# A change to a kernel

A Trainium2 kernel in raw Bass. Each change is traced through the code before it is run; then its result is given, and at the end why.

## The inputs

From the reference program:

~~~python
kernel_name = 'mk_gnn_preln_d2_gnn_r8_6f7f41'
~~~

The reference program's inputs, by name, type and shape:

~~~text
x: float32 [6250, 96]
src: int32 [106250]
dst: int32 [106250]
edge_attr_4: float32 [106250, 4]
edge_weight: float32 [106250]
L0_gnn_W_node: float32 [96, 96]
L0_gnn_b_node: float32 [96]
L0_gnn_g_node: float32 [96]
L0_gnn_beta_node: float32 [96]
L0_gnn_W_edge: float32 [4, 96]
L0_gnn_b_edge: float32 [96]
L0_gnn_g_edge: float32 [96]
L0_gnn_beta_edge: float32 [96]
L0_gnn_W_msg: float32 [288, 96]
L0_gnn_b_msg: float32 [96]
L0_gnn_g_msg: float32 [96]
L0_gnn_beta_msg: float32 [96]
L1_gnn_W1: float32 [96, 96]
L1_gnn_b1: float32 [96]
L1_gnn_W2: float32 [96, 96]
L1_gnn_b2: float32 [96]
~~~

## The kernel

This version passes the check below. Parts that the changes do not touch are left out, as marked.

~~~python
import numpy as np
import concourse.bass as bass
from concourse import mybir
ALU = mybir.AluOpType
ACT = mybir.ActivationFunctionType
AX = mybir.AxisListType
F32 = mybir.dt.float32
BF16 = mybir.dt.bfloat16
I32 = mybir.dt.int32
ds = bass.ds
N, D, E, DE = 6250, 96, 106250, 4
EPS = 1e-5
P = 128
TQ, QC, RC = 4, 4, 4
QE = TQ * P
NCH = -(-E // (QE * QC * RC)) * RC
NQ = NCH * QC
# ... lines 18 to 23 stand in the diff
LASTV = E - (NQ - 1) * QE
QB = NQ // 2
NCOL = NT + TR
W = 64
ROUNDS = -(-N // W)
FAR = float(1 << 20)
CLIP = 200.0
NB, NPART = 50, 125
HB = 5
NIB = NB // (2 * HB)
HALVES = ((0, 3), (3, HB))
NPAD = N + W
NS = 3
KS = NS * NS * DE
CREDIT = QR
def nth(n):
    return n + 1 + CREDIT
class Kernel:
    pass
def allocate(nc, k):
# ... lines 44 to 50 left out
    k.zeros = sb("zeros", [W, NS * D], BF16)
# ... lines 52 to 54 left out
    k.tables = sb("tables", [NPART, NB, 2, D])
    k.gathered = sb("gathered", [P, TR, D])
    k.src_cols = sb("src_cols", [P, NCOL], I32)
    k.src_stage = sb("src_stage", [P, TR], I32)
    k.edge_cols = sb("edge_cols", [P, NT, 2])
    k.rel_cols = sb("rel_cols", [P, NQ, TQ])
# ... lines 61 to 73 left out
    k.w_edge_parts = sb("w_edge_parts", [DE, NS, D], BF16)
# ... lines 75 to 86 left out
    k.node_stats = sb("node_stats", [D, 2 * NIB * 2, 6])
# ... lines 88 to 91 left out
    ring = k.gathered[:, :, :].rearrange("p t d -> p (t d)")
    hT_at = TR * D - 2 * HB * NPART
    k.hT = ring[:, hT_at:].rearrange("p (a b c) -> p a b c", a=2, b=HB)
    k.h = ring[0:NPART, hT_at - 2 * HB * D:hT_at].rearrange("p (a b c) -> p a b c", a=2, b=HB)
# ... lines 96 to 98 left out
    k.edge_parts = work[:, FW:FW + NS * FW // 2].bitcast(BF16).rearrange("p (s w) -> p s w", s=NS)
    at = [0]
    def view(shape, dt=F32, parts=P):
        words = int(np.prod(shape)) // (1 if dt == F32 else 2)
        v = work[0:parts, at[0]:at[0] + words]
        at[0] += words
# ... lines 105 to 108 left out
    k.edgeT = view([2, QE])
    passes_at = at[0]
    k.drow = view([2, QC * QE], BF16)
    k.p2w = view([2 * QC, 2 * D], BF16)
    k.onehotT = view([2, QE], BF16)
    k.onehot = view([2, TQ, W])
    k.pre = view([2, TQ, D])
    k.msg = view([2, TQ, D + 2])
    k.msg_sq = view([2, TQ, D])
    k.edgeT_more = work[:, at[0] - 2 * QE:at[0]].rearrange("p (a e) -> p a e", a=2)
    at[0] = passes_at
    k.p2_room = view([2, NB // XL * NS * D], BF16, NPART)
    at[0] = 0
    k.sumT = view([2, HB, NPART])
    k.nodeT = view([2, HB, NPART])
# ... lines 124 to 129 stand in the diff
    k.base_tab = nc.dram_tensor("base_tab", [2, QB], F32).ap()
def end_phase(nc, sems):
    nc.all_engine_barrier()
    for s in sems:
        nc.gpsimd.sem_clear(s)
    nc.all_engine_barrier()
def named(nc, k, *names):
    for n in names:
        if n not in k.sems:
            k.sems[n] = nc.alloc_semaphore(n)
    return [k.sems[n] for n in names]
def linker(eng, sem):
    n = [0]
    def link(ins):
        n[0] += 1
        ins.then_inc(sem, 1)
        eng.wait_ge(sem, n[0])
    return link
# ... lines 148 to 160 left out
def move_windows(nc, k, move):
    sems = named(nc, k, "move_link", "move_clipped", "move_stored")
    link_sem, clipped, stored = sems
    with nc.Block() as block:
        @block.vector
        def _(dve):
            link = linker(dve, link_sem)
# ... lines 168 to 176 left out
    end_phase(nc, sems)
def affine(dve, link, k, o, what):
# ... lines 179 to 182 left out
    link(dve.tensor_tensor(c[:, o + 5:o + 6], col(k, f"L0_gnn_beta_{what}"), c[:, o + 5:o + 6], ALU.subtract))
def layernorm_sums(dve, link, k):
# ... lines 185 to 189 left out
    link(dve.tensor_tensor(half, m0, m1, ALU.subtract))
# ... lines 191 to 195 left out
def tile_of(t, n):
    return t[:, ds(n, 1), :].rearrange("p a d -> p (a d)")
def half_turns(eng, step):
    with eng.Fori(0, NIB - 1) as it:
        for half in range(2):
            step(it * 2 + half, half, True)
    for half in range(2):
        step((NIB - 1) * 2 + half, half, False)
def normal_rows(act, k, g, half, turned, h_done):
    act.wait_ge(turned, nth(g - 2))
    for t in range(HB):
        n = g * HB + t
        ins = act.activation(k.h[:, half, t, :], tile_of(k.xs, n), ACT.Relu,
                             bias=k.shift[:, ds(n, 1)], scale=k.rstd[:, ds(n, 1)])
    ins.then_inc(h_done, 1)
def turn_rows(pe, k, bank, g, half, h_done, hT_done, turned):
    pe.wait_ge(h_done, nth(g))
    pe.wait_ge(hT_done, nth(g - 1))
    for i, (lo, hi) in enumerate(HALVES):
        for t in range(lo, hi):
            ins = pe.transpose(k.bank[bank + i][0:D, (t - lo) * NPART:(t - lo + 1) * NPART], k.h[:, half, t, :],
                               k.ident[0:NPART, 0:NPART])
    ins.then_inc(turned, 1)
def columns_out(dve, k, bank, g, half, turned, products_done, hT_done):
    dve.wait_ge(turned, nth(g))
    dve.wait_ge(products_done, nth(g - 2))
    for i, (lo, hi) in enumerate(HALVES):
        ins = dve.tensor_copy(k.hT[0:D, half, lo:hi, :].rearrange("p t n -> p (t n)"),
                              k.bank[bank + i][0:D, 0:(hi - lo) * NPART])
    ins.then_inc(hT_done, 1)
XL = 5
SB = 4
def first_phase(nc, k, a, ring):
    names = ("cleared", "consts_ready", "sums_cleared", "pool_link", "dve_link", "dst_landed", "src_landed",
             "edge_landed", "early_landed", "weights_landed", "base_ready", "base_stored", "base_back", "span_ready",
             "span_turned", "clipped", "rel_stored", "var_ready", "root_done", "norm_ready", "h_done", "turned",
# ... lines 232 to 238 stand in the diff
     span_turned, clipped, rel_stored, var_ready, root_done, norm_ready, h_done, turned,
# ... lines 240 to 250 stand in the diff
    room = k.gathered[:, :, :].rearrange("p t d -> p (t d)")
    dst_q = room[0:QB, 0:2 * QE].bitcast(I32).rearrange("p (b e) -> p b e", b=2)
    spans = room[0:QB, 2 * QE:4 * QE].rearrange("p (b e) -> p b e", b=2)
    dst_p = room[:, 4 * QE:4 * QE + NT].bitcast(I32)
    weight_p = room[:, 4 * QE + NT:4 * QE + 2 * NT]
    span_row = k.bank[5][0:1, 0:QB]
    tab = k.gather_tab.rearrange("(p b) d -> p b d", b=NB)
    p2 = k.p2_tab[0:N, :].rearrange("(p b) d -> p b d", b=NB)
    XB = NB // XL
    with nc.Block() as block:
        @block.sync
        def _(sp):
            sp.dma_start(dst_q, a["dst"].rearrange("(b q e) -> q b e", b=2, e=QE)).then_inc(dst_landed, 16)
            sp.dma_start(dst_p, a["dst_cols"]).then_inc(dst_landed, 16)
            sp.dma_start(weight_p, a["edge_weight"]).then_inc(dst_landed, 16)
# ... lines 266 to 268 left out
            for i in range(XL):
                sp.dma_start(k.xs[:, i * XB:(i + 1) * XB, :], xr[:, i * XB:(i + 1) * XB, :]).then_inc(x_landed[i], 16)
# ... lines 271 to 274 left out
            early += [(k.cols[:, i:i + 1], a[name].unsqueeze(1)) for i, name in enumerate(COLUMNS)]
            for dst, src in early:
                sp.dma_start(dst, src).then_inc(early_landed, 16)
            sp.dma_start(k.src_cols[:, :], a["src"]).then_inc(src_landed, 16)
# ... lines 279 to 286 left out
                    (k.w_gcn[0:D, 1, :], a["L1_gnn_W2"]), (k.p2_tab[N:NPAD, :], k.zeros[:, :])]
            late += [(k.b_gcn[:, i, :], a[name].unsqueeze(0).broadcast_to([NPART, D]))
                     for i, name in enumerate(("L1_gnn_b1", "L1_gnn_b2"))]
            for dst, src in late:
                sp.dma_start(dst, src).then_inc(weights_landed, 16)
            for i in range(NS):
                sp.wait_ge(edge_part, i + 1)
                rows = k.edge_tab[i * DE:(i + 1) * DE, :].rearrange("c (w f) -> (c w) f", f=FW)
                sp.dma_start(rows, k.edge_parts[:, i, :]).then_inc(parts_stored, 16)
                for j in range(NS):
                    r = (i * NS + j) * DE
                    sp.dma_start(k.w_edge_stack[r:r + DE, :], k.w_edge_parts[:, i, :]).then_inc(stack_ready, 16)
            with sp.Fori(0, NIB) as it:
                for half in range(2):
                    g = it * 2 + half
# ... lines 302 to 307 stand in the diff
            with sp.Fori(0, NI) as it:
                for c in range(CI):
                    sp.wait_ge(edge_mm, nth(it * QI + (c - 2) * QC + QC - 1))
                    load_stack(sp, k, c, it * CI + c).then_inc(landed[c], 16)
            for i in range(2):
                sp.wait_ge(p2_stored[i], 16 * len(range(i, XL, 2)))
            sp.wait_ge(weights_landed, 16 * len(late))
            sp.wait_ge(rel_stored, 16)
            message.sync(sp)
        @block.gpsimd
        def _(pool):
            link = linker(pool, pool_link)
            for t in (k.w12, k.w_node, k.w3, k.w3e):
                pool.memset(t[:, :], 0.0)
# ... lines 322 to 330 left out
            pool.tensor_copy(k.rel_cols[:, :, :].rearrange("p q j -> p (q j)"), dst_p).then_inc(cols_ready, 1)
            pool.tensor_copy(k.edge_cols[:, :, 1], weight_p).then_inc(cols_ready, 1)
            link(pool.iota(k.iota[:, :], [[1, W]], 0, 0, allow_small_or_imprecise_dtypes=True))
            for r in range(P // W):
                link(pool.iota(k.node_of_row[r * W:(r + 1) * W, :], [[0, 1]], 0, 1, allow_small_or_imprecise_dtypes=True))
            for t in (k.ones[:, :],):
                link(pool.memset(t, 1.0))
            for t in (k.sq_sum[:, :], k.aff_lhs[:, :, :], k.aff_node[:, :], k.nfT[D:P, :]):
                link(pool.memset(t, 0.0))
            link(pool.memset(k.nfT[D:D + 1, :], 1.0))
            link(pool.memset(k.aggT[:, :], 0.0))
            pool.sem_inc(sums_cleared, 1)
            for i in range(NS - 1):
                pool.wait_ge(edge_part, i + 1)
                pool.tensor_tensor(k.w_edge[:, :], k.w_edge[:, :], k.w_edge_parts[:, i, :], ALU.subtract)\
                    .then_inc(edge_rest, 1)
# ... lines 347 to 371 stand in the diff
                pe.sem_inc(s, CREDIT)
            pe.wait_ge(consts_ready, 1)
            pe.wait_ge(span_ready, 1)
            pe.transpose(span_row, k.span[:, 0:1], k.ident[0:QB, 0:QB]).then_inc(span_turned, 1)
            pe.wait_ge(early_landed, 16 * (3 + len(COLUMNS)))
            def turn(g, half):
                turn_rows(pe, k, 0, g, half, h_done, hT_done, turned)
            def products(g, half, more):
                if more or half == 0:
                    turn(g + 1, 1 - half)
                pe.wait_ge(hT_done, nth(g))
                pe.wait_ge(copied, nth(g - 1))
                for t in range(HB):
                    ins = pe.matmul(k.bank[2 + t // 2][0:NPART, (t % 2) * 2 * D:(t % 2 + 1) * 2 * D],
# ... lines 386 to 388 left out
                for i, (lo, hi) in enumerate(HALVES):
# ... lines 390 to 392 left out
            turn(0, 0)
            half_turns(pe, products)
            pe.sem_inc(edge_mm, CREDIT)
            pe.wait_ge(stack_ready, 16 * NS * NS)
            pe.wait_ge(hT_done, nth(2 * NIB - 1))
            pe.wait_ge(copied, nth(2 * NIB - 1))
            with pe.Fori(0, NI) as it:
                for q in range(QI):
                    n = it * QI + q
                    if q % QC == 0:
                        pe.wait_ge(landed[q // QC], it * 16 + 16)
                    pe.wait_ge(edge_act, nth(n - SB))
                    pe.matmul(k.bank[q % SB][0:D, :], k.w_edge_stack[:, :],
                              k.estack[:, q // QC, (q % QC) * QE:(q % QC + 1) * QE], start=True, stop=True)\
                      .then_inc(edge_mm, 1)
            pe.wait_ge(shift_ready, 1)
            pe.matmul(k.bank[2][:, 0:D], k.aff_lhs[:, 0, :], k.w3[0:D, :], start=True, stop=True).then_inc(shift_done, 1)
            pe.wait_ge(w3e_ready, 1)
            pe.wait_ge(flag_done, 1)
            pe.wait_ge(nf_done, nth(2 * NIB - 1))
# ... lines 413 to 420 stand in the diff
            edge_parts(k, act.copy, 0).then_inc(edge_part, 1)
            act.wait_ge(var_ready, 1)
            act.wait_ge(consts_ready, 1)
            act.activation(k.small[:, 3, :], k.small[:, 2, :], ACT.Sqrt, bias=k.eps[0:NPART, :]).then_inc(root_done, 1)
            act.wait_ge(norm_ready, 1)
            def copy_out(g, half, more):
                if more:
                    normal_rows(act, k, g + 2, half, turned, h_done)
                act.wait_ge(w12_done, nth(g))
                for b in range(-(-HB // 2)):
                    tiles = min(2, HB - 2 * b)
                    ins = act.copy(k.tables[:, ds(g * HB + 2 * b, tiles), :, :].rearrange("p a s d -> p (a s d)"),
                                   k.bank[2 + b][0:NPART, 0:tiles * 2 * D])
                ins.then_inc(copied, 1)
# ... lines 435 to 440 stand in the diff
                    n = it * QI + q
                    act.wait_ge(edge_mm, nth(n))
                    act.wait_ge(edge_stat, nth(n - SB))
                    act.activation(edge_buffer(k, q), k.bank[q % SB][0:D, :], ACT.Relu,
                                   bias=col(k, "L0_gnn_b_edge")).then_inc(edge_act, 1)
            act.wait_ge(edge_var, 1)
            act.activation(k.aff[:, 2:3], k.aff[:, 1:2], ACT.Sqrt, bias=k.eps[0:D, :]).then_inc(edge_root, 1)
            act.wait_ge(buffers_ready, 1)
            message.scalar(act)
        @block.vector
        def _(dve):
            link = linker(dve, dve_link)
            message.credit(dve)
            dve.memset(k.hT[D:P, :, :, :], 0.0).then_inc(hT_done, CREDIT)
# ... lines 455 to 458 left out
            link(dve.tensor_tensor(k.rel_rows[:, :, :], k.rel_rows[:, :, :],
                                   k.base_q[:, :].unsqueeze(2).broadcast_to([QB, 2, QE]), ALU.subtract))
# ... lines 461 to 463 left out
            for b in range(NB):
                if b % XB == 0:
                    dve.wait_ge(x_landed[b // XB], 16)
# ... lines 467 to 476 left out
            def nodes(g, half, more):
                if more or half == 0:
                    columns_out(dve, k, 0, g + 1, 1 - half, turned, products_done, hT_done)
                dve.wait_ge(products_done, nth(g))
                for i, (lo, hi) in enumerate(HALVES):
                    w = (hi - lo) * NPART
                    ins = dve.tensor_scalar(k.nfT[0:D, ds((g * HB + lo) * NPART, w)], k.bank[6 + i][0:D, 0:w],
                                            col(k, "L0_gnn_b_node"), 0.0, ALU.add, ALU.max)
                ins.then_inc(nf_done, 1)
                dve.wait_ge(nf_done, nth(g))
                for i, (lo, hi) in enumerate(HALVES):
                    dve.bn_stats(tile_of(k.node_stats, g * 2 + i),
                                 k.nfT[0:D, ds((g * HB + lo) * NPART, (hi - lo) * NPART)])
            columns_out(dve, k, 0, 0, 0, turned, products_done, hT_done)
# ... lines 491 to 496 stand in the diff
                                   k.base_all[:, :].unsqueeze(2).broadcast_to([P, NQ, TQ]), ALU.subtract))
            clip_windows(dve, link, k, clipped)
            dve.wait_ge(span_turned, 1)
            link(dve.tensor_reduce(k.span[0:1, 1:2], span_row, AX.X, ALU.max))
            link(dve.tensor_scalar(k.flag[:, :], k.span[0:1, 1:2], float(W), None, ALU.is_ge))
            dve.sem_inc(flag_done, 1)
            dve.wait_ge(parts_stored, 16 * NS)
            link(dve.memset(k.edgeT[D:P, :, :], 0.0))
            link(dve.memset(k.edgeT[D:D + 1, :, :], 1.0))
            dve.sem_inc(edge_stat, CREDIT)
            with dve.Fori(0, NI) as it:
                for q in range(QI):
                    n = it * QI + q
                    dve.wait_ge(edge_act, nth(n))
# ... lines 511 to 520 left out
            link(dve.tensor_copy(k.aff_lhs[:, 0, D:D + 1], k.aff[:, 5:6]))
            dve.sem_inc(shift_ready, 1)
            link(dve.tensor_scalar(k.w3e[0:D, :], k.w3[0:D, :], k.aff[:, 4:5], None, ALU.mult))
            dve.wait_ge(shift_done, 1)
            link(dve.tensor_tensor(k.w3e[D:D + 1, :], k.bank[2][D:D + 1, 0:D], k.b_msg_row[D:D + 1, :], ALU.add))
            dve.sem_inc(w3e_ready, 1)
            message.vector(dve)
    end_phase(nc, sems + x_landed + message.sems)
def load_stack(sp, k, room, chunk):
    return sp.dma_start(k.estack[:, room, :], k.edge_tab[:, ds(chunk * QC * QE, QC * QE)].unsqueeze(0)
                        .broadcast_to([NS, NS * DE, QC * QE]))
def edge_parts(k, copy, i):
    copy(k.w_edge_parts[:, i, :], k.w_edge[:, :])
    return copy(k.edge_parts[:, i, :], k.edge_raw)
def edge_buffer(k, q):
# ... lines 536 to 560 stand in the diff
    act.copy(k.src_stage[:, c * CT:(c + 1) * CT], k.src_cols[:, ds((it + 1) * TR + c * CT, CT)]).then_inc(staged, 1)
def window_bases(eng, k, it, c):
    return [eng.value_load(k.base_int[0:1, ds(it * QR + c * QC + q, 1)], min_val=0, max_val=N) for q in range(QC)]
class MessagePass:
    def __init__(self, nc, k, ring):
# ... lines 566 to 577 stand in the diff
            for c in range(RC):
                last = it * QR + (c - 2) * QC + QC - 1
                i = it * RC + c
                sp.wait_ge(self.edge_product, nth(last))
                load_stack(sp, k, c % 2, i).then_inc(self.est_landed[c % 2], 16)
# ... lines 583 to 588 stand in the diff
                    slot = (c % 2) * QC + q
                    sp.dma_start(k.p2w[0:W, slot, :], k.p2_tab[ds(bases[q], W), 0:2 * D]).then_inc(self.p2_landed[c % 2], 16)
                    sp.dma_start(k.p2w[W:P, slot, 0:D], k.p2_tab[ds(bases[q], W), 2 * D:3 * D])\
                      .then_inc(self.p2_landed[c % 2], 16)
    def tensor(self, pe):
        k, ring = self.k, self.ring
        for s in (self.edge_product, self.pre_done, self.seg_done):
            pe.sem_inc(s, CREDIT)
        def edge(it, q):
            if q % QC == 0:
                pe.wait_ge(self.est_landed[q // QC % 2], it * (16 * RC // 2) + 16 * (q // QC // 2 + 1))
            pe.wait_ge(self.edge_relu, nth(it * QR + q - 2))
            pe.matmul(k.bank[q % 2][0:D, :], k.w_edge_stack[:, :],
                      k.estack[:, q // QC % 2, (q % QC) * QE:(q % QC + 1) * QE], start=True, stop=True)\
              .then_inc(self.edge_product, 1)
        def message(it, q):
            n = it * QR + q
            c = q // QC
            if q % QC == 0:
                pe.wait_ge(self.p2_landed[c % 2], it * (32 * QC * RC // 2) + 32 * QC * (c // 2 + 1))
            pe.wait_ge(self.edge_relu, nth(n))
            pe.wait_ge(self.onehotT_done, nth(n))
            pe.wait_ge(self.add_done, nth(n - 2))
            slot = (c % 2) * QC + q % QC
            for j in range(TQ):
# ... lines 614 to 619 left out
        def sums(it, q):
            n = it * QR + q
            pe.wait_ge(self.square_done, nth(n))
            pe.wait_ge(self.onehot_done, nth(n))
            pe.wait_ge(self.sum_done, nth(n - 2))
            for j in range(TQ):
                pe.matmul(k.bank[4 + q % 2][0:D + 2, 0:W], k.msg[:, q % 2, j, 0:D + 2], k.onehot[:, q % 2, j, :],
                          start=(j == 0), stop=(j == TQ - 1))
            for j in range(TQ):
                ins = pe.matmul(k.bank[6 + q % 2][0:1, 0:D], k.msg[:, q % 2, j, D:D + 1],
                                k.msg_sq[:, q % 2, j, :], start=(j == 0), stop=(j == TQ - 1))
            ins.then_inc(self.seg_done, 1)
        with pe.Fori(0, NIT) as it:
            edge(it, 0)
            for q in range(QR):
                if q + 1 < QR:
                    edge(it, q + 1)
                message(it, q)
                if q >= 1:
# ... lines 639 to 645 stand in the diff
            act.sem_inc(s, CREDIT)
        def edge(it, q):
            n = it * QR + q
            act.wait_ge(self.edge_product, nth(n))
            act.wait_ge(self.pre_done, nth(n - 2))
            act.activation(k.edgeT[0:D, q % 2, :], k.bank[q % 2][0:D, :], ACT.Relu,
                           bias=col(k, "L0_gnn_b_edge")).then_inc(self.edge_relu, 1)
        with act.Fori(0, NIT) as it:
            edge(it, 0)
            for q in range(QR):
# ... lines 656 to 662 stand in the diff
                act.activation(k.msg[:, q % 2, :, 0:D], k.pre[:, q % 2, :, :], ACT.Relu).then_inc(self.relu_done, 1)
                act.wait_ge(self.relu_done, nth(n))
                act.activation(k.msg_sq[:, q % 2, :, :], k.msg[:, q % 2, :, 0:D], ACT.Square)\
                   .then_inc(self.square_done, 1)
    def credit(self, dve):
        for s in (self.add_done, self.onehotT_done, self.onehot_done, self.sum_done):
            dve.sem_inc(s, CREDIT)
    def vector(self, dve):
        k, ring = self.k, self.ring
        def onehots(it, q):
            n = it * QR + q
            c = q // QC
            if q % QC == 0:
                dve.wait_ge(self.rows_landed[c % 2], it * (16 * RC // 2) + 16 * (c // 2 + 1))
            dve.wait_ge(self.pre_done, nth(n - 2))
            dve.tensor_scalar(k.onehotT[:, q % 2, :], k.drow[:, c % 2, (q % QC) * QE:(q % QC + 1) * QE],
                              k.node_of_row[:, :], None, ALU.is_equal).then_inc(self.onehotT_done, 1)
            dve.wait_ge(self.seg_done, nth(n - 2))
            dve.tensor_copy(k.msg[:, q % 2, :, D:D + 2], k.edge_cols[:, ds(n * TQ, TQ), :])
            dve.tensor_tensor(k.onehot[:, q % 2, :, :], k.iota[:, :].unsqueeze(1).broadcast_to([P, TQ, W]),
                              k.rel_cols[:, ds(n, 1), :].rearrange("p a j -> p (a j)").unsqueeze(2)
                              .broadcast_to([P, TQ, W]), ALU.is_equal).then_inc(self.onehot_done, 1)
        def add_sums(it, q, base):
            n = it * QR + q
            dve.wait_ge(self.seg_done, nth(n))
            dve.wait_ge(self.sum_done, nth(n - 1))
            window = k.aggT[0:D + 2, ds(base, W)]
            dve.tensor_tensor(window, window, k.bank[4 + q % 2][0:D + 2, 0:W], ALU.add)
            dve.tensor_tensor(k.sq_sum[:, :], k.sq_sum[:, :], k.bank[6 + q % 2][0:1, 0:D], ALU.add)\
               .then_inc(self.sum_done, 1)
        with dve.Fori(0, NIT) as it:
            onehots(it, 0)
            for q in range(QR):
# ... lines 696 to 703 stand in the diff
                                  k.bank[2 + q % 2][:, 0:TQ * D].rearrange("p (j d) -> p j d", j=TQ), ALU.add)\
                   .then_inc(self.add_done, 1)
                if q >= 1:
                    if (q - 1) % QC == 0:
                        bases = window_bases(dve, k, it, (q - 1) // QC)
                    add_sums(it, q - 1, bases[(q - 1) % QC])
            add_sums(it, QR - 1, bases[QC - 1])
def message_pass(nc, k, ring):
    message = MessagePass(nc, k, ring)
    with nc.Block() as block:
        @block.gpsimd
        def _(pool):
            message.gpsimd(pool)
        @block.sync
        def _(sp):
            message.sync(sp)
        @block.tensor
        def _(pe):
            message.tensor(pe)
        @block.scalar
        def _(act):
            message.stage_first(act)
            message.scalar(act)
        @block.vector
        def _(dve):
            message.credit(dve)
            message.vector(dve)
    end_phase(nc, message.sems)
def gcn_pass(nc, k, ring):
    sems = named(nc, k, "staged", "turns", "onehot_done", "seg_done", "sum_done",
                 "pick_done")
    staged, turns, onehot_done, seg_done, sum_done, pick_done = sems
# ... lines 736 to 745 stand in the diff
        @block.tensor
        def _(pe):
            pe.sem_inc(seg_done, CREDIT)
            with pe.Fori(0, NIT) as it:
                for q in range(QR):
                    n = it * QR + q
                    if q % QC == 0:
                        pe.wait_ge(ring[q // QC], it * (16 * CT) + 16 * CT)
                    pe.wait_ge(onehot_done, nth(n))
                    pe.wait_ge(sum_done, nth(n - 2))
                    for j in range(TQ):
                        ins = pe.matmul(k.bank[q % 2][0:D, 0:W], k.gathered[:, q * TQ + j, :], k.onehot[:, q % 2, j, :],
                                        start=(j == 0), stop=(j == TQ - 1))
                    ins.then_inc(seg_done, 1)
        @block.vector
        def _(dve):
            for s in (sum_done, onehot_done, pick_done):
                dve.sem_inc(s, CREDIT)
            def weights(it, q):
                n = it * QR + q
                dve.wait_ge(seg_done, nth(n - 2))
                hot = k.onehot[:, q % 2, :, :]
                dve.tensor_tensor(hot, k.iota[:, :].unsqueeze(1).broadcast_to([P, TQ, W]),
                                  k.rel_cols[:, ds(n, 1), :].rearrange("p a j -> p (a j)").unsqueeze(2)
                                  .broadcast_to([P, TQ, W]), ALU.is_equal).then_inc(pick_done, 1)
                dve.wait_ge(pick_done, nth(n))
                dve.tensor_tensor(hot, hot, k.edge_cols[:, ds(n * TQ, TQ), 1:2].broadcast_to([P, TQ, W]), ALU.mult)\
                   .then_inc(onehot_done, 1)
            def add_sums(it, q, base):
                n = it * QR + q
                dve.wait_ge(seg_done, nth(n))
                dve.wait_ge(sum_done, nth(n - 1))
                window = k.aggT[0:D, ds(base, W)]
                dve.tensor_tensor(window, window, k.bank[q % 2][0:D, 0:W], ALU.add).then_inc(sum_done, 1)
            with dve.Fori(0, NIT) as it:
                weights(it, 0)
                for q in range(QR):
                    if q + 1 < QR:
# ... lines 784 to 787 left out
    end_phase(nc, sems)
def restart_ring(nc, ring):
    nc.all_engine_barrier()
    nc.gpsimd.dma_reset(range(ring[0].num, ring[-1].num + 1))
    for s in ring:
        nc.gpsimd.sem_clear(s)
    nc.all_engine_barrier()
def further_windows(nc, k, ring, run):
    wide = nc.values_load(k.flag[0:1, 0:1], min_val=0, max_val=1)
    with nc.If(wide > 0):
        with nc.Fori(1, ROUNDS):
            restart_ring(nc, ring)
            move_windows(nc, k, W)
            run(nc, k, ring)
        move_windows(nc, k, -W * (ROUNDS - 1))
def copy_sums(act, k, g, half, read, copied):
    by_tile = k.aggT[:, 0:N].rearrange("k (p b) -> k b p", b=NB)
    act.wait_ge(read, nth(g - 2))
    act.copy(k.sumT[:, half, :, :], by_tile[:, ds(g * HB, HB), :]).then_inc(copied, 1)
def clear_sums(pool, k, copied, cleared):
    pool.wait_ge(copied, nth(2 * NIB - 1))
    pool.memset(k.aggT[0:D, :], 0.0).then_inc(cleared, 1)
    pool.wait_ge(cleared, 1)
def between_phase(nc, k):
    sems = named(nc, k, "dve_link", "square_turned", "var_ready", "root_done", "maps_ready", "maps_done", "sum_product",
                 "added", "deg_ready", "deg_root", "sum_copied", "node_copied", "norm_ready", "cleared")
    (link_sem, square_turned, var_ready, root_done, maps_ready, maps_done, sum_product, added, deg_ready,
     deg_root, sum_copied, node_copied, norm_ready, cleared) = sems
    table = TableProduct(nc, k, 0)
    c = k.aff
    with nc.Block() as block:
# ... lines 819 to 822 left out
        def _(pe):
# ... lines 824 to 832 left out
            with pe.Fori(0, NIB) as it:
# ... lines 834 to 844 left out
            def step(g, half, more):
                if more or half == 0:
                    table.turn(pe, g + 1, 1 - half)
                table.products(pe, g, half)
            table.turn(pe, 0, 0)
            half_turns(pe, step)
        @block.scalar
        def _(act):
# ... lines 853 to 858 left out
            with act.Fori(0, NIB) as it:
                for half in range(2):
                    g = it * 2 + half
                    copy_sums(act, k, g, half, sum_product, sum_copied)
                    act.copy(k.nodeT[:, half, :, :].rearrange("p t n -> p (t n)"),
                             k.nfT[:, ds(g * HB * NPART, HB * NPART)]).then_inc(node_copied, 1)
# ... lines 865 to 869 left out
            with act.Fori(0, NIB) as it:
# ... lines 871 to 873 left out
        def _(dve):
            link = linker(dve, link_sem)
# ... lines 876 to 880 left out
            link(dve.scalar_tensor_tensor(c[:, 17:18], k.bank[0][0:D, 0:1], 1.0 / E, c[:, 22:23], ALU.mult, ALU.subtract))
# ... lines 882 to 896 left out
            with dve.Fori(0, NIB) as it:
                for half in range(2):
# ... lines 899 to 901 left out
                    xt = k.xs[:, ds(g * HB, HB), :]
                    dve.tensor_scalar(k.deg[:, 0:1, ds(g * HB, HB)].rearrange("p a t -> p t a"), got[:, :, D:D + 1],
# ... lines 904 to 908 left out
            dve.wait_ge(added, nth(2 * NIB - 1))
# ... lines 910 to 928 left out
    end_phase(nc, sems + table.sems)
class TableProduct:
    def __init__(self, nc, k, layer):
        self.k, self.layer = k, layer
        self.sems = named(nc, k, "t_h_done", "t_turned", "t_hT_done", "t_products_done", "t_scaled", "t_stored0",
                          "t_stored1")
        self.h_done, self.turned, self.hT_done, self.products_done, self.scaled, stored0, stored1 = self.sems
# ... lines 936 to 942 left out
    def turn(self, pe, g, half):
        turn_rows(pe, self.k, 4, g, half, self.h_done, self.hT_done, self.turned)
# ... lines 945 to 954 left out
    def scale(self, dve, g, half):
        k = self.k
        dve.wait_ge(self.products_done, nth(g))
        dve.tensor_tensor(k.tables[:, ds(g * HB, HB), 0, :],
                          k.bank[6 + half][0:NPART, 0:HB * D].rearrange("p (t d) -> p t d", t=HB),
                          by_node(k, g), ALU.mult).then_inc(self.scaled, 1)
    def sync(self, sp):
        k = self.k
        tab = k.gather_tab.rearrange("(p b) d -> p b d", b=NB)
        with sp.Fori(0, NIB) as it:
            for half in range(2):
                g = it * 2 + half
                sp.wait_ge(self.scaled, nth(g))
                sp.dma_start(tab[:, ds(g * HB, HB), :], k.tables[:, ds(g * HB, HB), 0, :])\
                    .then_inc(self.stored[half], 16)
        for s in self.stored:
            sp.wait_ge(s, NIB * 16)
def by_node(k, g):
    return k.dinv[:, ds(g * HB, HB)].unsqueeze(2).broadcast_to([NPART, HB, D])
def turn_sums(pe, k, g, half, copied, read, turned):
    pe.wait_ge(copied, nth(g))
# ... lines 976 to 979 left out
def mix_rows(dve, k, layer, g, half, turned, added, spread, mixed):
    u = k.mix_room[:, half, :, :]
    dve.wait_ge(turned, nth(g))
    dve.tensor_tensor(u, k.bank[half][0:NPART, 0:HB * D].rearrange("p (t d) -> p t d", t=HB),
                      k.tables[:, ds(g * HB, HB), 0, :], ALU.add).then_inc(added, 1)
# ... lines 985 to 989 left out
def second_table_phase(nc, k):
    sems = named(nc, k, "sum_copied", "sum_turned", "added", "spread", "mixed", "cleared")
    sum_copied, sum_turned, added, spread, mixed, cleared = sems
    table = TableProduct(nc, k, 1)
    with nc.Block() as block:
# ... lines 995 to 998 left out
        def _(pe):
            pe.sem_inc(sum_turned, CREDIT)
            table.credit_tensor(pe)
            def step(g, half, more):
                if more:
                    turn_sums(pe, k, g + 2, half, sum_copied, added, sum_turned)
                if more or half == 0:
                    table.turn(pe, g + 1, 1 - half)
# ... lines 1007 to 1009 left out
            table.turn(pe, 0, 0)
# ... lines 1011 to 1049 left out
    end_phase(nc, sems + table.sems)
def output_phase(nc, k, out):
    sems = named(nc, k, "sum_copied", "sum_turned", "added", "spread", "mixed", "out_done", "stored0", "stored1")
    sum_copied, sum_turned, added, spread, mixed, out_done, stored0, stored1 = sems
    stored = (stored0, stored1)
    rows = out.rearrange("(p b) d -> p b d", b=NB)
    with nc.Block() as block:
        @block.scalar
        def _(act):
            act.sem_inc(sum_copied, CREDIT)
            with act.Fori(0, NIB) as it:
# ... lines 1061 to 1063 left out
        def _(pe):
            pe.sem_inc(sum_turned, CREDIT)
            with pe.Fori(0, NIB) as it:
# ... lines 1067 to 1069 left out
        def _(dve):
            for s in (added, spread, mixed, out_done):
                dve.sem_inc(s, CREDIT)
            with dve.Fori(0, NIB) as it:
                for half in range(2):
                    g = it * 2 + half
                    dve.wait_ge(out_done, nth(g - 2))
                    mix_rows(dve, k, 1, g, half, sum_turned, added, spread, mixed)
                    dve.wait_ge(mixed, nth(g))
                    xt = k.xs[:, ds(g * HB, HB), :]
                    dve.scalar_tensor_tensor(xt, k.mix_room[:, half, :, :], 0.0, xt, ALU.max, ALU.add)\
                       .then_inc(out_done, 1)
        @block.sync
        def _(sp):
            with sp.Fori(0, NIB) as it:
                for half in range(2):
                    g = it * 2 + half
                    sp.wait_ge(out_done, nth(g))
                    sp.dma_start(rows[:, ds(g * HB, HB), :], k.xs[:, ds(g * HB, HB), :]).then_inc(stored[half], 16)
            sp.wait_ge(stored0, NIB * 16)
            sp.wait_ge(stored1, NIB * 16)
def gnn_kernel(nc, a, out):
# ... lines 1092 to 1098 stand in the diff
    gcn_pass(nc, k, rings[1])
    further_windows(nc, k, rings[1], gcn_pass)
    second_table_phase(nc, k)
    gcn_pass(nc, k, rings[2])
    further_windows(nc, k, rings[2], gcn_pass)
    output_phase(nc, k, out)
def laid_out(inputs):
    a = {n: np.ascontiguousarray(v) for n, v in inputs.items()}
    def padded(v, fill, n=EP):
        return np.concatenate([v, np.full((n - v.shape[0],) + v.shape[1:], fill, v.dtype)])
    dst = padded(a["dst"], int(FAR))
    a["dst"] = dst
    a["dst_cols"] = np.ascontiguousarray(dst.reshape(NT, P).T)
    a["src"] = np.ascontiguousarray(padded(a["src"], 0, NCOL * P).reshape(NCOL, P).T)
    a["edge_weight"] = np.ascontiguousarray(padded(a["edge_weight"], 0).reshape(NT, P).T)
    a["edge_attr_4"] = np.ascontiguousarray(padded(a["edge_attr_4"], 0).T).reshape(P, DE * EP // P)
    return a
def kernel(**inputs):
# ... lines 1117 to 1120 left out
    for name, v in laid_out(inputs).items():
        arrays[f"in_{name}"] = v
        args[name] = nc.dram_tensor(f"in_{name}", v.shape, mybir.dt.from_np(v.dtype), kind="ExternalInput").ap()
    out = nc.dram_tensor("out", (N, D), F32, kind="ExternalOutput").ap()
# ... lines 1125 to 1127 left out
~~~

## The check

Each version is built for the chip and then run in the instruction-level simulator with its race detector on. The run must end, and the outputs must be finite and agree with the reference within bounds. A version can fail by a data race, a semaphore race, a deadlock, NaN or inf, wrong values, a read of memory that it has not written, or a refusal by the build. The simulator fills memory that was never written with NaN and refuses most reads of bytes that still belong to an earlier tile. The race detector takes semaphore waits and drains, with what follows from them, as order. Queue order serves between TensorE's matmuls and transposes, except in the row-tile case below; on another engine it does not order a compute instruction's write after an earlier compute instruction's read, whatever the distance. It also counts as data races, when nothing orders them, two engines on one PSUM bank and 32-partition quadrant, reads included; two matmuls from different row tiles of one tiling mode into one bank and quadrant; and two Pool instructions in which different Q7 cores both read or both write the same 16 partitions, the cores being counted from each operand's start partition. A wait on an engine's compute instruction covers its earlier compute instructions. Most reads of SBUF or PSUM bytes last written under another tensor's name are refused, padding included.

## Change 1, to the kernel above

~~~diff
--- before.py
+++ after.py
@@ -18,6 +18,7 @@
 NT = NQ * TQ
 EP = NT * P
 NIT = NCH // RC
+GC = RC - 1
 QR = QC * RC
 TR = QR * TQ
 CT = QC * TQ
@@ -124,6 +125,7 @@
     k.mix_room = view([2, HB, D], parts=NPART)
     k.bank = [nc.alloc_psum_tensor(f"bank{i}", [P, 512], F32) for i in range(8)]
     k.gather_tab = nc.dram_tensor("gather_tab", [N, D], F32).ap()
+    k.stash_tab = nc.dram_tensor("stash_tab", [P, NIT, CT * D], F32).ap()
     k.p2_tab = nc.dram_tensor("p2_tab", [NPAD, NS * D], BF16).ap()
     k.edge_tab = nc.dram_tensor("edge_tab", [NS * DE, EP], BF16).ap()
     k.rel_tab = nc.dram_tensor("rel_tab", [NQ, QE], BF16).ap()
@@ -232,7 +234,7 @@
              "hT_done", "w12_done", "products_done", "copied", "nf_done", "tab_stored0", "tab_stored1", "edge_part", "edge_rest",
              "parts_stored", "stack_ready", "flag_done", "rows_landed_a", "rows_landed_b", "edge_mm", "edge_act", "edge_stat",
              "edge_var", "edge_root", "shift_ready", "shift_done", "w3e_ready", "buffers_ready",
-             "p2_link", "cols_ready")
+             "p2_part", "p2_rest", "p2_stored0", "p2_stored1", "cols_ready", "stash_turns", "stash_staged")
     sems = named(nc, k, *names)
     (cleared, consts_ready, sums_cleared, pool_link, dve_link, dst_landed, src_landed,
      edge_landed, early_landed, weights_landed, base_ready, base_stored, base_back, span_ready,
@@ -240,11 +242,14 @@
      hT_done, w12_done, products_done, copied, nf_done, tab_stored0, tab_stored1, edge_part, edge_rest,
      parts_stored, stack_ready, flag_done, rows_landed_a, rows_landed_b, edge_mm, edge_act, edge_stat,
      edge_var, edge_root, shift_ready, shift_done, w3e_ready, buffers_ready,
-     p2_link, cols_ready) = sems
-    p2_stored = [nc.alloc_semaphore(f"p2_stored{i}") for i in range(2)]
+     p2_part, p2_rest, p2_stored0, p2_stored1, cols_ready, stash_turns, stash_staged) = sems
+    p2_stored = (p2_stored0, p2_stored1)
     x_landed = named(nc, k, *[f"x_landed{i}" for i in range(XL)])
     landed, tab_stored = (rows_landed_a, rows_landed_b), (tab_stored0, tab_stored1)
     message = MessagePass(nc, k, ring)
+    stash_landed = [nc.alloc_semaphore(f"stash_landed{c}") for c in range(RC)]
+    stash_saved = [nc.alloc_semaphore(f"stash_saved{c}") for c in range(RC)]
+    k.stash_full = [(stash_saved[c], stash_uses(c) * 16) for c in range(RC)]
     NI, CI = NCH // 2, 2
     QI = CI * QC
     FW = DE * EP // P
@@ -302,6 +307,10 @@
                     sp.wait_ge(copied, nth(g))
                     sp.dma_start(tab[:, ds(g * HB, HB), :], k.tables[:, ds(g * HB, HB), 0, :])\
                         .then_inc(tab_stored[half], 16)
+            for i in range(XL):
+                sp.wait_ge(p2_part, NS * (i + 1))
+                sp.dma_start(p2[:, i * XB:(i + 1) * XB, :], p2_piece(k, i % 2).rearrange("p t s d -> p t (s d)"))\
+                    .then_inc(p2_stored[i % 2], 16)
             sp.wait_ge(clipped, 1)
             sp.dma_start(k.rel_tab.rearrange("(b q) e -> q b e", b=2), k.rel_clip[:, :, :]).then_inc(rel_stored, 16)
             sp.wait_ge(parts_stored, 16 * NS)
@@ -347,25 +356,15 @@
                 pool.tensor_tensor(k.edge_raw, k.edge_raw, k.edge_parts[:, i, :], ALU.subtract).then_inc(edge_rest, 1)
             pool.wait_ge(edge_rest, 2 * (NS - 1))
             edge_parts(k, pool.tensor_copy, NS - 1).then_inc(edge_part, 1)
+            pool.wait_ge(src_landed, 16)
             for s in tab_stored:
                 pool.wait_ge(s, 16 * NIB)
             pool.wait_ge(products_done, nth(2 * NIB - 1))
-            def target_parts():
-                plink = linker(pool, p2_link)
-                pool.wait_ge(copied, nth(2 * NIB - 1))
-                pool.wait_ge(parts_stored, 16 * NS)
-                for i in range(XL):
-                    if i >= 2:
-                        pool.wait_ge(p2_stored[i % 2], 16 * (i // 2))
-                    piece = p2_piece(k, i % 2)
-                    rest = k.tables[:, i * XB:(i + 1) * XB, 1, :]
-                    for s, at in ((0, 0), (1, 2), (2, 1)):
-                        plink(pool.tensor_copy(piece[:, :, at, :], rest))
-                        if s < NS - 1:
-                            plink(pool.tensor_tensor(rest, rest, piece[:, :, at, :], ALU.subtract))
-                    pool.dma_start(p2[:, i * XB:(i + 1) * XB, :], piece.rearrange("p t s d -> p t (s d)"))\
-                        .then_inc(p2_stored[i % 2], 16)
-            message.gpsimd(pool, target_parts)
+            stash_rows(pool, k, stash_landed, stash_saved, stash_staged, stash_turns)
+            for c in range(GC):
+                pool.tensor_copy(k.src_stage[:, c * CT:(c + 1) * CT], k.src_cols[:, c * CT:(c + 1) * CT])\
+                    .then_inc(message.staged, 1)
+            message.gpsimd(pool)
         @block.tensor
         def _(pe):
             for s in (turned, w12_done, products_done):
@@ -413,8 +412,6 @@
             message.tensor(pe)
         @block.scalar
         def _(act):
-            act.wait_ge(src_landed, 16)
-            message.stage_first(act)
             for s in (h_done, copied):
                 act.sem_inc(s, CREDIT)
             act.wait_ge(edge_landed, 32)
@@ -435,6 +432,16 @@
             for half in range(2):
                 normal_rows(act, k, half, half, turned, h_done)
             half_turns(act, copy_out)
+            act.wait_ge(copied, nth(2 * NIB - 1))
+            act.wait_ge(parts_stored, 16 * NS)
+            for i in range(XL):
+                if i >= 2:
+                    act.wait_ge(p2_stored[i % 2], 16 * (i // 2))
+                for s, at in enumerate((0, 2, 1)):
+                    if s:
+                        act.wait_ge(p2_rest, (NS - 1) * i + s)
+                    act.copy(p2_piece(k, i % 2)[:, :, at, :], k.tables[:, i * XB:(i + 1) * XB, 1, :])\
+                       .then_inc(p2_part, 1)
             act.sem_inc(edge_act, CREDIT)
             with act.Fori(0, NI) as it:
                 for q in range(QI):
@@ -491,6 +498,11 @@
             dve.wait_ge(edge_rest, 2)
             edge_parts(k, dve.tensor_copy, 1).then_inc(edge_part, 1)
             half_turns(dve, nodes)
+            for i in range(XL):
+                rest = k.tables[:, i * XB:(i + 1) * XB, 1, :]
+                for s, at in ((0, 0), (1, 2)):
+                    dve.wait_ge(p2_part, NS * i + s + 1)
+                    dve.tensor_tensor(rest, rest, p2_piece(k, i % 2)[:, :, at, :], ALU.subtract).then_inc(p2_rest, 1)
             dve.wait_ge(base_back, 16)
             dve.wait_ge(cols_ready, 2)
             link(dve.tensor_tensor(k.rel_cols[:, :, :], k.rel_cols[:, :, :],
@@ -536,25 +548,54 @@
     return (k.edgeT if q % SB < 2 else k.edgeT_more)[0:D, q % 2, :]
 def p2_piece(k, i):
     return k.p2_room[:, i, :].rearrange("p (t s d) -> p t s d", t=NB // XL, s=NS)
-def gather_rows(pool, k, ring, staged, used, turns, first_turn_then=None):
-    def turn(it):
-        for c in range(RC):
-            pool.wait_ge(staged, it * RC + c + 1)
+def gather_tiles(pool, k, c, landed):
+    for t in range(c * CT, (c + 1) * CT):
+        pool.indirect_dma_start(k.gathered[:, t, :], None, k.gather_tab,
+                                bass.IndirectOffsetOnAxis(ap=k.src_stage[:, t:t + 1], axis=0)).then_inc(landed[c], 16)
+def stash_rows(pool, k, landed, saved, staged, turns):
+    def gather(n, it, i):
+        c = (i + GC) % RC
+        pool.tensor_copy(k.src_stage[:, c * CT:(c + 1) * CT], k.src_cols[:, ds(n * TR + GC * CT, CT)])\
+            .then_inc(staged, 1)
+        pool.wait_ge(staged, n + 1)
+        pool.sem_inc(turns, 1)
+        gather_tiles(pool, k, c, landed)
+    def save(n, times, i):
+        c = (i + GC) % RC
+        pool.wait_ge(landed[c], times * (16 * CT))
+        pool.sem_inc(turns, 1)
+        pool.dma_start(k.stash_tab[:, ds(n, 1), :].rearrange("p a w -> p (a w)"),
+                       k.gathered[:, c * CT:(c + 1) * CT, :].rearrange("p t d -> p (t d)")).then_inc(saved[c], 16)
+    for i in range(RC):
+        gather(i, 0, i)
+        if i >= 1:
+            save(i - 1, 1, i - 1)
+    with pool.Fori(1, NIT // RC) as it:
+        for i in range(RC):
+            pool.wait_ge(saved[(i + GC) % RC], it * 16)
+            pool.sem_inc(turns, 1)
+            gather(it * RC + i, it, i)
+            save(it * RC + i - 1, it + 1 if i else it, (i - 1) % RC)
+    for i in range(NIT % RC):
+        pool.wait_ge(saved[(i + GC) % RC], NIT // RC * 16)
+        gather(NIT - NIT % RC + i, NIT // RC, i)
+        save(NIT - NIT % RC + i - 1, NIT // RC + (1 if i else 0), (i - 1) % RC)
+    save(NIT - 1, NIT // RC + 1, NIT % RC - 1)
+    for c in range(GC):
+        pool.wait_ge(saved[c], stash_uses(c) * 16)
+def stash_uses(c):
+    return len(range((c - GC) % RC, NIT, RC))
+def gather_rows(pool, k, ring, staged, used, turns, chunks):
+    with pool.Fori(0, NIT) as it:
+        for c in range(chunks):
+            pool.wait_ge(staged, it * chunks + c + 1)
             pool.wait_ge(used, nth(it * QR + c * QC + QC - 1 - QR))
             pool.sem_inc(turns, 1)
-            for t in range(c * CT, (c + 1) * CT):
-                pool.indirect_dma_start(k.gathered[:, t, :], None, k.gather_tab,
-                                        bass.IndirectOffsetOnAxis(ap=k.src_stage[:, t:t + 1], axis=0))\
-                    .then_inc(ring[c], 16)
-    if first_turn_then:
-        turn(0)
-        first_turn_then()
-    with pool.Fori(1 if first_turn_then else 0, NIT) as it:
-        turn(it)
-    for c in range(RC):
-        pool.wait_ge(ring[c], NIT * 16 * QC * TQ)
-def stage_first(act, k, staged):
-    for c in range(RC):
+            gather_tiles(pool, k, c, ring)
+    for c in range(chunks):
+        pool.wait_ge(ring[c], NIT * 16 * CT)
+def stage_first(act, k, staged, chunks):
+    for c in range(chunks):
         act.copy(k.src_stage[:, c * CT:(c + 1) * CT], k.src_cols[:, c * CT:(c + 1) * CT]).then_inc(staged, 1)
 def stage_next(act, k, it, c, ring, staged):
     act.wait_ge(ring[c], it * (16 * CT) + 16 * CT)
@@ -566,12 +607,14 @@
         self.k, self.ring = k, ring
         self.sems = named(nc, k, "staged", "turns", "add_done", "edge_product", "edge_relu",
                           "onehotT_done", "onehot_done", "pre_done", "relu_done", "square_done", "seg_done", "sum_done",
-                 "rows_landed0", "rows_landed1", "est_landed0", "est_landed1", "p2_landed0", "p2_landed1")
+                 "rows_landed0", "rows_landed1", "est_landed0", "est_landed1", "p2_landed0", "p2_landed1",
+                          "reloaded")
         (self.staged, self.turns, self.add_done, self.edge_product, self.edge_relu, self.onehotT_done,
          self.onehot_done, self.pre_done, self.relu_done, self.square_done, self.seg_done, self.sum_done) = self.sems[0:12]
         self.rows_landed, self.est_landed, self.p2_landed = self.sems[12:14], self.sems[14:16], self.sems[16:18]
-    def gpsimd(self, pool, first_turn_then=None):
-        gather_rows(pool, self.k, self.ring, self.staged, self.add_done, self.turns, first_turn_then)
+        self.reloaded = self.sems[18]
+    def gpsimd(self, pool):
+        gather_rows(pool, self.k, self.ring, self.staged, self.add_done, self.turns, GC)
     def sync(self, sp):
         k, ring = self.k, self.ring
         with sp.Fori(0, NIT) as it:
@@ -583,6 +626,12 @@
                 sp.wait_ge(self.onehotT_done, nth(last))
                 sp.dma_start(k.drow[:, c % 2, :], k.rel_tab[ds(i * QC, QC), :].rearrange("q e -> (q e)")
                              .unsqueeze(0).broadcast_to([P, QC * QE])).then_inc(self.rows_landed[c % 2], 16)
+                if c == 1:
+                    for s, n in k.stash_full:
+                        sp.wait_ge(s, n)
+                    sp.wait_ge(self.add_done, nth(it * QR - 1))
+                    sp.dma_start(k.gathered[:, GC * CT:TR, :].rearrange("p t d -> p (t d)"),
+                                 k.stash_tab[:, ds(it, 1), :].rearrange("p a w -> p (a w)")).then_inc(self.reloaded, 16)
                 bases = window_bases(sp, k, it, c)
                 sp.wait_ge(self.pre_done, nth(last))
                 for q in range(QC):
@@ -639,7 +688,7 @@
                     sums(it, q - 1)
             sums(it, QR - 1)
     def stage_first(self, act):
-        stage_first(act, self.k, self.staged)
+        stage_first(act, self.k, self.staged, GC)
     def scalar(self, act):
         k, ring = self.k, self.ring
         for s in (self.edge_relu, self.relu_done, self.square_done):
@@ -656,7 +705,7 @@
                 n = it * QR + q
                 if q + 1 < QR:
                     edge(it, q + 1)
-                if q % QC == 0:
+                if q % QC == 0 and q // QC < GC:
                     stage_next(act, k, it, q // QC, ring, self.staged)
                 act.wait_ge(self.add_done, nth(n))
                 act.wait_ge(self.seg_done, nth(n - 2))
@@ -696,8 +745,10 @@
                 n = it * QR + q
                 if q + 1 < QR:
                     onehots(it, q + 1)
-                if q % QC == 0:
+                if q % QC == 0 and q // QC < GC:
                     dve.wait_ge(ring[q // QC], it * (16 * CT) + 16 * CT)
+                elif q % QC == 0:
+                    dve.wait_ge(self.reloaded, it * 16 + 16)
                 dve.wait_ge(self.pre_done, nth(n))
                 dve.wait_ge(self.relu_done, nth(n - 2))
                 dve.tensor_tensor(k.pre[:, q % 2, :, :], k.gathered[:, q * TQ:(q + 1) * TQ, :],
@@ -736,10 +787,10 @@
     with nc.Block() as block:
         @block.gpsimd
         def _(pool):
-            gather_rows(pool, k, ring, staged, seg_done, turns)
+            gather_rows(pool, k, ring, staged, seg_done, turns, RC)
         @block.scalar
         def _(act):
-            stage_first(act, k, staged)
+            stage_first(act, k, staged, RC)
             with act.Fori(0, NIT) as it:
                 for c in range(RC):
                     stage_next(act, k, it, c, ring, staged)
@@ -1092,7 +1143,8 @@
     k = Kernel()
     k.sems = {}
     allocate(nc, k)
-    rings = [[nc.alloc_semaphore(f"{name}_landed{c}") for c in range(RC)] for name in ("message", "first", "second")]
+    rings = [[nc.alloc_semaphore(f"{name}_landed{c}") for c in range(chunks)]
+             for name, chunks in (("message", GC), ("first", RC), ("second", RC))]
     first_phase(nc, k, a, rings[0])
     further_windows(nc, k, rings[0], message_pass)
     between_phase(nc, k)
~~~

### Trace

1. Hunks in order.
   - Constants: `GC = RC - 1`. E=106250 gives NCH=52, NQ=208, NT=832, NIT=13, QR=16, TR=64, CT=16, CREDIT=16, GC=3.
   - DRAM `stash_tab` [128,13,1536] F32 is added.
   - Names: `p2_link` goes; `p2_part`, `p2_rest`, `p2_stored0/1`, `stash_turns`, `stash_staged` come. `stash_landed` and `stash_saved` are allocated outside `sems`.
   - SP: the p2 stores move here.
   - Pool: `target_parts` goes; `src_landed` wait, `stash_rows` and three copies into `src_stage` on `message.staged` come.
   - Act: loses `stage_first` in the first phase and gains the bf16 copies. DVE gains the subtractions.
   - Helpers: `gather_tiles`, `stash_rows`, `stash_uses`, and `gather_rows` with `chunks`.
   - MessagePass: semaphore `reloaded`, a reload on SP at c==1, and GC guards on Act and DVE.
   - gcn passes RC; the message ring has three semaphores.

2. Stash prologue. Slot c=(i+3)%4, so n=0,1,2,3 use slots 3,0,1,2. Does `save` wait for its own gather? After gather 1, `save(0, 1, 0)` waits `landed[3]` ≥ 256, and gather 0 added 16·16=256. Saves 1 and 2 wait slots 0 and 1 likewise. Save 3 is left for the loop.

3. Loop `Fori(1, 3)`. At it=1, i=0: `saved[3]` ≥ 16 is met by save 0; gather 4 refills slot 3; `save(3, 1, 3)` waits `landed[2]` ≥ 256, which is gather 3. At i=1: `saved[0]` ≥ 16 is save 1; gather 5; `save(4, 2, 0)` waits `landed[3]` ≥ 512, gathers 0 and 4. At it=2, i=3: `saved[2]` ≥ 32, saves 3 and 7, the latter issued at it=2, i=0. No wait looks forward.

4. Tail, NIT%RC=1: `saved[3]` ≥ 48 from saves 0, 4, 8; gather 12; `save(11, 3, 3)` waits `landed[2]` ≥ 768 from gathers 3, 7, 11; `save(12, 4, 0)` waits `landed[3]` ≥ 1024. `stash_uses` gives 3,3,3,4 for slots 0 to 3, which sums to 13. The last source column is 12·64+48+16=832=NT, inside `src_cols`.

5. Can `src_stage` be overwritten while an indirect DMA reads it? Each refill of slot c follows `saved[c]`, which follows `landed[c]`. The message copies into slots 0..2 follow `pool.wait_ge(saved[c], stash_uses(c) * 16)`. `src_cols` is covered by `pool.wait_ge(src_landed, 16)`. int32 row numbers are below 2^24, so the copy is exact.

6. First write to `gathered`. Slot 3 holds words 4608..6143, where `hT` (4894 on) and part of `h` sit; slots 0 and 1 hold the dst and span rooms. The removed version issued all four chunks after the same `tab_stored` and `products_done` waits. `products_done` at its last value covers PE's reads of `h` and `hT`. The Pool reads of `dst_p` and `weight_p` are followed by `link(...)` waits, which cover earlier Pool instructions.

7. Reload. SP waits all of `stash_full` (48,48,48,64), then `add_done` nth(it·16−1). So saves have landed in DRAM and slot 3's readers from the last trip have finished. DVE reads after `reloaded` ≥ it·16+16. Does SP's wait hang? At it=1 it needs the add of quad 15, whose p2 and edge stacks SP issued at it=0, c=3. Pool's stash needs only earlier SP stores. Both progress.

8. p2 counts. For piece i, Act s=0 makes `p2_part` 3i+1; DVE waits 3i+1 and makes `p2_rest` 2i+1; Act s=1 waits `(NS-1)*i+1`; DVE waits 3i+2 and makes 2i+2; Act s=2 waits it and makes 3i+3; SP waits 3(i+1). At i=4: 13, 9, 14, 10, 15. DVE's two in-place subtractions are linked through Act. Places 0, 2, 1 match the removed order.

9. Reuse of a piece. At i=2 Act waits `p2_stored[0]` ≥ 16; at i=4 ≥ 32. That store follows Act's third copy, which follows both DVE reads. `parts_stored` at 48 frees the edge room. `p2_room` spans 2880 words over `drow`, `p2w` and 64 words of `onehotT`; SP waits 48 and 32 before loading them, and DVE writes `onehotT` only after `rows_landed`.

10. Deadlock among p2 neighbours. DVE finishes `half_turns` before the p2 loop, so Act's `copied` can finish. SP waits `p2_part` before `clipped`, and DVE gives `clipped` after its subtractions. Act then starts `edge_act`. No cycle.

11. `message.staged` now has two incrementing engines in the first phase: Pool's three copies, then Act's `stage_next`. Can an Act increment meet Pool's wait for 2? Act's first follows `ring[0]` ≥ 256, whose gathers Pool issued after `staged` ≥ 1. The copies for chunks 1 and 2 stand ahead of those gathers in Pool's queue, but the wait for 1 names only the first copy. The skill page on PSUM says the GpSimd queue is strict FIFO, and the indirect DMA is itself generated by Pool; the GPSIMD page warns that consecutive Pool instructions are no barrier between cores. So a strict reading leaves copy 1's increment and Act's first unordered. In execution three small copies end long before sixteen gathers land. This stays the one open doubt.

12. Later counts on `staged`: it=1 waits 4, 5, 6, and Act's it=0 gives three. `stage_next` is guarded by `q // QC < GC`. In `message_pass` Act alone stages. `rings[0]` has indices 0..2, and every `ring[...]` use is guarded.

13. Clears. `reloaded` is in `self.sems`. `stash_saved` is never cleared, so repeated passes find the waits met and `stash_tab` unchanged. `p2_stored` is now fed by SP and cleared with `sems` after SP waited it in full.

14. Weighing. Counts, slots and buffer reuse agree. The riskiest new access is the reload of slot 3 over a stash gather, closed by `sp.wait_ge(s, n)` over `k.stash_full` and the `add_done` wait. The likeliest fault is a semaphore race on `staged` from step 11. The forecast leans to a pass.

Verdict before the run: it passes the check (chance of passing: 58 in 100).

### Result

The version failed with a semaphore race.

~~~text
SemaphoreRace: Activation (I-2525) increments semaphore 168:staged from 3 to 4 and is not ordered after Pool (I-1370)'s wait for it >= 2, which can be met by Pool (I-1300) (incremented it to 2) and also by this update: on hardware the wait may pass after either.
~~~

## Trying a fix

Step 11 named this as its open doubt. Pool's copies raise `staged` (168) to 3. Activation's I-2525 is `stage_next`, 3 to 4, reached through `ring[0]` and `staged` >= 1 only, so the second copy, I-1300, is ordered before neither it nor its wait, I-1370. A Pool wait for `GC` before any gather supplies that order.

~~~diff
--- before.py
+++ after.py
@@ -365,4 +365,5 @@
                 pool.tensor_copy(k.src_stage[:, c * CT:(c + 1) * CT], k.src_cols[:, c * CT:(c + 1) * CT])\
                     .then_inc(message.staged, 1)
+            pool.wait_ge(message.staged, GC)
             message.gpsimd(pool)
         @block.tensor
~~~

All three copies now precede the first gather, and Activation increments only after `ring[0]` has filled. Its increment is therefore ordered after the increments that the waits for 1, 2 and 3 count, and after the new wait. That wait needs only Pool's own three copies, so it cannot hang. Later waits, from 4 on, keep their counts. The remaining risk is a second fault in the stash, the reload or the p2 hand-over that the race hid. Chance of passing: 83 in 100.

The patched version passed the check.

The run confirms that the added wait clears the race and that no second fault shows in the check; the patched version was not run on a chip. The patch cures the fault. It gives up only the chance for the first gathers to be issued before the second and third copies have counted. Another place to mend would be inside the copy loop, with a wait for `c + 1` after each copy.

## Why change 1 failed

For a wait for at least a count, an uncounted increment is safe when it is ordered after the wait, or after the increments that the wait counted. Here Activation's I-2525 was ordered after neither Pool's wait for 2, I-1370, nor the second copy, I-1300, which that wait counted. Before the change, `message.stage_first(act)` put the first copies on Act, so one engine made every increment of `staged`.

On a chip (not run), harm would be stale offsets in chunk 1. The GPSIMD page's warning about its cores leaves that unclear.

The trace in hindsight. Step 11 reached the race and then discounted it: "In execution three small copies end long before sixteen gathers land." Duration was taken as order, although between Pool and Activation here the check accepts only waits, drains and what follows from them. Step 14 named the same race as the likeliest fault, yet forecast a pass over a doubt that no line closed.

Step 11's question named the pair that the message reports, Act's increment against Pool's wait for 2.

The trace did not ask what protected `staged` in the old kernel.

Step 6 leaves out slot 2 (words 3072 to 4607): `h` starts at word 4894−960=3934, and `weight_p` runs to word 3711, so both reach into that slot. Step 7 says that "Pool's stash needs only earlier SP stores"; it also waits for `src_landed`, a load, and for PE's `products_done`, neither of which needs the reload. Neither point bears on the failure.

To carry over. When a change moves some increments of a counting semaphore to a second engine, check for each wait for at least a count that every increment it does not count is ordered after that wait, or after the increments that the wait counted. Expected durations do not close it.
